# A change to a kernel

A Trainium2 kernel in raw Bass. Each change is traced through the code before it is run; then its result is given, and at the end why.

## The inputs

From the reference program:

~~~python
kernel_name = 'mk_xattn_ffn_d2_seqx_r4_3f2755'
~~~

The reference program's inputs, by name, type and shape:

~~~text
x: float32 [16, 128, 512]
ctx_2048: float32 [16, 128, 512]
L0_xattn_w_in: float32 [384, 128]
L0_xattn_b_in: float32 [384]
L0_xattn_w_out: float32 [128, 128]
L0_xattn_b_out: float32 [128]
L0_xattn_w_ct: float32 [128, 128]
L0_xattn_b_ct: float32 [128]
L0_ffn_weight1: bfloat16 [1408, 512]
L0_ffn_weight2: bfloat16 [1408, 512]
L0_ffn_weight3: bfloat16 [512, 1408]
L1_xattn_wq: float32 [512, 512]
L1_xattn_bq: float32 [512]
L1_xattn_wkv: float32 [1024, 512]
L1_xattn_bkv: float32 [1024]
L1_xattn_wp: float32 [512, 512]
L1_xattn_bp: float32 [512]
L1_ffn_gate_w: float32 [32, 512]
L1_ffn_bias: float32 [32]
L1_ffn_w_gate: float32 [32, 256, 512]
L1_ffn_w_up: float32 [32, 256, 512]
L1_ffn_w_down: float32 [32, 512, 256]
L1_ffn_sg: float32 [256, 512]
L1_ffn_su: float32 [256, 512]
L1_ffn_sd: float32 [512, 256]
~~~

## The kernel

This version passes the check below. Parts that the changes do not touch are left out, as marked.

~~~python
import math
from contextlib import ExitStack
import concourse.bass as bass
from concourse import mybir
ALU = mybir.AluOpType
ACT = mybir.ActivationFunctionType
AX = mybir.AxisListType
F32 = mybir.dt.float32
F16 = mybir.dt.float16
BF16 = mybir.dt.bfloat16
U32 = mybir.dt.uint32
P = 128
# ... lines 13 to 18 left out
QT = D // P
# ... lines 20 to 22 left out
KT = D // P
BLK = 64
WCOL = 3 * FF * D // P
# ... lines 26 to 49 left out
def phase_layer0_attention(nc, T, I):
    ctx = ExitStack()
    sb = lambda n, s, d: ctx.enter_context(nc.sbuf_tensor(n, s, d))
# ... lines 53 to 57 left out
    x, wn = T["x"], T["wn"]
# ... lines 59 to 65 left out
    bias = sb("bias0", [P, 5], F32)
# ... lines 67 to 84 left out
    ot = sb("o_t", [P, D], F32)
# ... lines 86 to 144 left out
    def ge(e, s, v):
        if not isinstance(v, int) or v > 0:
            e.wait_ge(s, v)
# ... lines 148 to 157 left out
    def chunk_cols(qt):
        lo, hi = max(0, qt * P - BAND), min(D, qt * P + P + BAND)
        return lo, hi, lo - (qt * P - BAND)
# ... lines 161 to 167 left out
    columns = lambda m: blocked(wn[:, bass.ds(m * CH, CH)])
# ... lines 169 to 171 left out
    MNB = MBLK // P
# ... lines 173 to 176 left out
    with nc.Block() as block:
        @block.sync
        def _(sp):
            load_x(sp, 0)
            sp.dma_start(w_in[:], I["w_in_t"].rearrange("e (c o) -> e c o", c=3)).then_inc(s_w, 16)
            sp.dma_start(bias[:, 0:3], I["b_in"]).then_inc(s_w, 16)
            sp.dma_start(bv_row[:], row(I["b_in_row"][2 * P:3 * P])).then_inc(s_w, 16)
            load_x(sp, 1)
            sp.dma_start(bias[:, 3:4], I["b_out"]).then_inc(s_wo, 16)
            sp.dma_start(bias[:, 4:5], I["b_ct"]).then_inc(s_wo, 16)
# ... lines 187 to 230 left out
        def _(pool):
# ... lines 232 to 243 left out
            def load_nf(m):
                src = I[("nf_w1", "nf_w2", "nf_w3")[m]]
                n = src.shape[1]
                pool.dma_start(wn[:, m * MCOL:(m + 1) * MCOL].rearrange("p (t n) -> p t n", n=n),
# ... lines 248 to 284 left out
        def _(act):
# ... lines 286 to 288 left out
            def root(lo, hi):
                act.wait_ge(s_mv, hi)
                act.activation(std[:, lo:hi], mv[:, lo:hi, 1:2], ACT.Sqrt, bias=T["eps"][:, 0:1]).then_inc(s_std, 1)
            root(0, 2)
            def first_part(i, b, k):
# ... lines 294 to 297 left out
                act.activation(parts[:, k, 0, :], G[k][:], ACT.Identity, bias=bias[:, k:k + 1]).then_inc(s_p1, 1)
# ... lines 299 to 301 left out
            def norm_x(i, b):
                ge(act, s_proj, 2 * i - 2)
                ge(act, s_vp, i - 1)
                act.activation(xn[:, b, :], x[:, i, :], ACT.Identity, bias=nmr[:, i, :], scale=rstd[:, i, :]).then_inc(s_xn, 1)
            def nf4_sign(m, g, k):
# ... lines 307 to 309 left out
                act.activation(above[:, g, k, :], lvl[:, g, :], ACT.Sign, bias=cut[:, k - NDV:k - NDV + 1]).then_inc(s_sg, 1)
            def exps(u, c):
# ... lines 312 to 314 left out
                act.activation(pt[:, c, :], SP[c % 2][:].rearrange("p a w -> p (a w)")[:, a:z], ACT.Exp, scale=D0 ** -0.5).then_inc(s_e, 1)
# ... lines 316 to 323 left out
            def relu(i):
                act.wait_ge(s_op, i + 1)
                ge(act, s_y, i)
                act.activation(ro[:], G[0][:], ACT.Relu, bias=bias[:, 3:4]).then_inc(s_ro, 1)
            def magnitudes(k):
# ... lines 329 to 332 left out
                act.activation(buf, blocked(wn[:, m * MCOL:(m + 1) * MCOL])[:, lo:hi, :], ACT.Abs).then_inc(s_abs, 1)
# ... lines 334 to 338 left out
            def square_sum(b):
                n = b - DVE_ROWS
                ge(act, s_rs2, n - 1)
                act.activation(unread[:, n % 2, :], x[:, b, :], ACT.Square, bias=negmean[:, b, :], accum_out=sqsum[:, b, :]).then_inc(s_rs2, 1)
# ... lines 343 to 361 left out
            act.activation(std[:, DVE_ROWS:NB], sqsum[:, DVE_ROWS:NB], ACT.Sqrt, scale=1.0 / D, bias=T["eps"][:, 0:1]).then_inc(s_std, 1)
# ... lines 363 to 402 left out
        def _(pe):
# ... lines 404 to 414 left out
            def smax(u, b, g, c):
                hp, qt = c // QT, c % QT
                lo, hi, off = chunk_cols(qt)
                m = M[c % 2]
                ge(pe, s_mx, 8 * u + c - 1)
                for k in range(2):
                    h = 4 * g + 2 * hp + k
                    mm = pe.matmul(m[:, k, off:off + hi - lo], qst[0:96, b, h, qt * P:qt * P + P],
# ... lines 423 to 427 left out
            def scores(u, b, g, c):
                kp, j = c // 4, c % 4
                h = 4 * g + j
                ge(pe, s_e, 8 * u + c - 1)
                s = SP[c % 2]
                a, z = kept(kp)
                pe.matmul(s[:].rearrange("p a w -> p (a w)")[:, a:z], identb[:],
                          mask[:].rearrange("p a w -> p (a w)")[:, a:z], start=True, stop=False)
                for k in range(2):
                    kt = 2 * kp + k
                    lo, hi, off = chunk_cols(kt)
                    mm = pe.matmul(s[:, k, off:off + hi - lo], kst[0:98, b, h, kt * P:(kt + 1) * P],
                                   qst[0:98, b, h, lo:hi], start=False, stop=(k == 1))
                mm.then_inc(s_s, 1)
            def pv(u, b, g, kp):
# ... lines 443 to 445 left out
                for k in range(2):
                    kt = 2 * kp + k
                    lo, hi, off = chunk_cols(kt)
                    for j in range(4):
                        mm = pe.matmul(O[32 * j:32 * j + 32, lo:hi], va[:, b, kt, 4 * g + j, :],
                                       pt[:, 4 * kp + j, k * WIN + off - kept(kp)[0]:k * WIN + off - kept(kp)[0] + hi - lo],
                                       start=(kt == 0), stop=(kt == QT - 1), skip_group_check=True)
# ... lines 453 to 470 left out
            def nf4_sum(m, g, ks):
# ... lines 472 to 476 left out
                for k in ks:
                    mm = pe.matmul(NF[:], ident16[:] if k < NDV else half16[:, k - NDV, :], above[:, g, k, :], start=(k == 0), stop=(k == NLV - 1), skip_group_check=True)
# ... lines 479 to 507 left out
            def body(j, i, b, first, last, final):
                for c in range(8):
# ... lines 510 to 519 left out
                    scores(2 * i, b, 0, c)
# ... lines 521 to 552 left out
                for c in range(8):
# ... lines 554 to 560 left out
                    scores(2 * i + 1, b, 1, c)
# ... lines 562 to 614 left out
        def _(dve):
# ... lines 616 to 636 left out
            def resid_part(i, k):
                dve.wait_ge(s_p1, 2 * i + k + 1)
                ge(dve, s_p3, 2 * i + k - 1)
                dve.scalar_tensor_tensor(out=resid[:, k, :], in0=G[k][:], scalar=bias[:, k:k + 1],
# ... lines 641 to 655 left out
            def take_max(u, g, c):
                hp, qt = c // QT, c % QT
                lo, hi, off = chunk_cols(qt)
                dve.wait_ge(s_smax, 8 * u + c + 1)
                if c == 0:
                    ge(dve, s_mT, u - 1)
                ge(dve, s_mx, 8 * u + c - 1)
                dve.nop(nofuse=True)
                for k in range(2):
                    at = 8 * hp + QT * k + qt
                    op = dve.tensor_tensor_reduce(masked[:, c % 2, k, off:off + hi - lo], M[c % 2][:, k, off:off + hi - lo], mask[:, k, off:off + hi - lo],
                                                  1.0, -3e38, ALU.add, ALU.max, mx[:, g, at:at + 1])
                op.then_inc(s_mx, 1)
# ... lines 669 to 692 left out
            def add_x(i):
                dve.wait_ge(s_ct, i + 1)
                dve.scalar_tensor_tensor(out=x[:, i, :], in0=G[1][:], scalar=bias[:, 4:5], in1=x[:, i, :],
# ... lines 696 to 709 left out
            def block_max(j):
# ... lines 711 to 715 left out
                dve.tensor_reduce(sc1[:, m * MNB + lo:m * MNB + hi], buf[:, :, 0:BLK // 8], AX.X, ALU.max).then_inc(s_am, 1)
# ... lines 717 to 721 left out
            def block_recip(lo, hi):
                at = slice(lo * MNB, hi * MNB)
                dve.wait_ge(s_am, 1 if lo == 0 else 5)
                chain(dve.tensor_scalar(rsc1[:, at], sc1[:, at], TINY, None, ALU.max))
                chain(dve.reciprocal(rsc1[:, at], rsc1[:, at]))
            def block_sums(lo, hi):
                dve.wait_ge(s_scr, 16 if lo == 0 else 32)
                dve.tensor_reduce(sums[0:SBP, lo:hi], sca[:, lo:hi].rearrange("p m s k -> p m (s k)"), AX.X, ALU.add).then_inc(s_sum, 1)
# ... lines 730 to 732 left out
            def block_scales(lo, hi):
# ... lines 734 to 738 left out
                chain(dve.tensor_reduce(t, a, AX.X, ALU.max, apply_absolute_value=True))
# ... lines 740 to 749 left out
            dve.tensor_reduce(sc1[:, 0:MNB], blocked(wn[:, 0:MCOL]), AX.X, ALU.max, apply_absolute_value=True).then_inc(s_am, 1)
# ... lines 751 to 754 left out
            for c in range(8):
                take_max(0, 0, c)
            max_parts(0, 0)
            for c in range(8):
                take_max(1, 1, c)
# ... lines 760 to 785 left out
            def body(j, i, b, first, last, final):
                second = isinstance(i, int) and i == 1
                for c in range(8):
                    if not final:
                        take_max(2 * i + 2, 0, c)
# ... lines 791 to 813 left out
                for c in range(8):
                    if not final:
                        take_max(2 * i + 3, 1, c)
# ... lines 817 to 852 left out
            dve.tensor_reduce(T["wmax"][:], rep[:, 0:2 * MBLK // P].rearrange("p (m k) -> p m k", m=2), AX.X, ALU.max,
# ... lines 854 to 859 left out
def attention_weights(nc, ctx, nat):
    sb = lambda n, s, d: ctx.enter_context(nc.sbuf_tensor(n, s, d))
    sem = lambda n: ctx.enter_context(nc.semaphore(n))
    return {
        "bank": ctx.enter_context(nc.psum_tensor("c_r0", [P, D], F32)),
# ... lines 865 to 871 left out
        "bqk": sb("c_bqk", [P, 2 * KT], F32),
        "bv": sb("c_bv", [P, D], F32),
        "bp": sb("c_bp", [P, D], F32),
        "wq_t": sb("c_wq_t", [P, KT, D], BF16),
        "mv": sb("c_mv", [P, NB, 2], F32),
        "std": sb("c_std", [P, NB, 1], F32),
        "rstd": sb("c_rstd", [P, NB, 1], F32),
        "s_w": sem("c_w"), "s_wr": sem("c_wrow_in"), "s_wch": sem("c_w_int"), "s_wi": sem("c_w_step"),
        "s_wT": sem("c_w_turn"), "s_wc": sem("c_w_copy"), "s_ctx": [sem("c_ctx0"), sem("c_ctx1")], "s_k": sem("c_k_mm"),
        "s_z": sem("c_zero"), "s_mv": sem("c_mv_done"), "s_std": sem("c_std_done"), "s_rstd": sem("c_rstd_done"),
    }
def load_attention_weights(sp, W, I):
    for m, name in enumerate(("wq", "wp")):
        sp.dma_start(W["nat"][:, m, :, :], I[name].rearrange("(o p) n -> p o n", p=P)).then_inc(W["s_w"], 16)
    sp.dma_start(W["kv"][:], I["wkv_t"].rearrange("(k p) n -> p k n", p=P)).then_inc(W["s_wr"], 16)
    sp.dma_start(W["bqk"][:, 0:KT], I["bq"]).then_inc(W["s_wr"], 16)
    sp.dma_start(W["bqk"][:, KT:2 * KT], I["bk"]).then_inc(W["s_wr"], 16)
    sp.dma_start(W["bv"][:], row(I["bv"])).then_inc(W["s_wr"], 16)
    sp.dma_start(W["bp"][:], row(I["bp"])).then_inc(W["s_wr"], 16)
CG = 2 * P
EARLY = NB - 4
def context_tiles(T):
# ... lines 894 to 900 stand in the diff
WEIGHT_PARTS = 9
def round_attention_weights(dve, W, ident, part):
    nat, s_wi = W["nat"], W["s_wi"]
    if part < 2:
        dve.wait_ge(W["s_w"], 32)
        dve.tensor_reduce(W["absmax"][:, part], nat[:, part], AX.X, ALU.max, apply_absolute_value=True).then_inc(s_wi, 1)
    elif part == 2:
        dve.wait_ge(s_wi, 2)
        dve.tensor_scalar(W["scale"][:], W["absmax"][:], 1.0 / 127.0, 1e-8, ALU.mult, ALU.max).then_inc(s_wi, 1)
        dve.wait_ge(s_wi, 3)
        dve.reciprocal(W["recip"][:], W["scale"][:]).then_inc(s_wi, 1)
    elif part < 5:
        m = part - 3
        dve.wait_ge(s_wi, 4)
        for t in range(KT):
            op = dve.tensor_scalar(nat[:, m, t, :], nat[:, m, t, :], W["recip"][:, m, t:t + 1], RND, ALU.mult, ALU.add)
        op.then_inc(s_wi, 1)
    elif part < 7:
        m = part - 5
        dve.wait_ge(s_wi, 5 + m)
        dve.tensor_scalar(W["int"][:, m], nat[:, m], -RND, None, ALU.add).then_inc(W["s_wch"], 1)
    elif part == 7:
# ... lines 923 to 927 left out
def phase_layer0_ffn(nc, T, I, W):
    ctx = ExitStack()
    sb = lambda n, s, d: ctx.enter_context(nc.sbuf_tensor(n, s, d))
# ... lines 931 to 934 left out
    x, wn, ident, identb, ones = T["x"], T["wn"], T["ident"], T["identb"], T["ones"]
# ... lines 936 to 968 left out
    def ge(e, s, val):
        if not isinstance(val, int) or val > 0:
            e.wait_ge(s, val)
# ... lines 972 to 1006 left out
    with nc.Block() as block:
# ... lines 1008 to 1013 left out
        def _(pool):
# ... lines 1015 to 1019 left out
            pool.memset(first_key_tiles(T), 0.0).then_inc(W["s_z"], 1)
        @block.tensor
        def _(pe):
# ... lines 1023 to 1030 left out
            for p, (what, n, _, _) in enumerate(order):
# ... lines 1032 to 1038 left out
                for t, (col, m, f) in enumerate(banks[n]):
                    mm = pe.transpose(bank16(PS[place(p)], BF16)[:, t * P:(t + 1) * P], wn[:, col:col + P], identb[:])
# ... lines 1041 to 1103 left out
        def _(act):
            copy = lambda d, s: act.activation(d, s, ACT.Copy)
            def root(gi):
                act.wait_ge(s_mv, GT * gi + GT)
                ge(act, s_rstd, 2 * gi)
                act.activation(std[:], mv[:, :, 1:2], ACT.Sqrt, bias=T["eps"][:, 0:1]).then_inc(s_std, 1)
            turned = 0
            for p, (what, n, _, _) in enumerate(order):
# ... lines 1112 to 1118 left out
                elif what == "x" and n % 2 == 0:
# ... lines 1120 to 1128 left out
            def body(g, last):
                for ft in range(FT):
# ... lines 1131 to 1133 left out
                    if ft == 4 and last:
                        act.wait_ge(W["s_mv"], 1)
                        act.activation(W["std"][:, 0:EARLY], W["mv"][:, 0:EARLY, 1:2], ACT.Sqrt, bias=T["eps"][:, 0:1]).then_inc(W["s_std"], 1)
# ... lines 1137 to 1145 left out
        def _(dve):
# ... lines 1147 to 1150 left out
            def rows(gi, t):
                return x[:, bass.ds(GT * gi + t, 1), :].rearrange("p o d -> p (o d)")
            def row_stats(gi, t):
                ge(dve, s_n, GT * gi)
                dve.bn_stats(stats[:, t, :], rows(gi, t)).then_inc(s_st, 1)
# ... lines 1156 to 1164 left out
            def split_rows(gi, t):
# ... lines 1166 to 1169 left out
                dve.tensor_scalar(xn[:, t % 2, :], rows(gi, t), mv[:, t, 0:1], rstd[:, t, :], ALU.subtract, ALU.mult).then_inc(s_n, 1)
# ... lines 1171 to 1177 left out
            dve.tensor_reduce(wm[:], PS[7][0:2, 0:P], AX.X, ALU.max).then_inc(s_wm, 1)
# ... lines 1179 to 1195 left out
            for p, (what, n, _, _) in enumerate(order):
# ... lines 1197 to 1201 left out
                elif what == "x" and n % 2 == 1:
# ... lines 1203 to 1212 left out
            def body(g, last):
                for ft in range(FT):
# ... lines 1215 to 1226 left out
                    else:
                        if ft < GT:
                            row_stats(g + 1, ft)
                        elif ft == GT + 1:
                            invert(g + 1)
                        elif ft > GT + 1 and ft < 2 * GT + 2:
# ... lines 1233 to 1238 left out
                for t in range(GT):
                    dve.scalar_tensor_tensor(out=rows(g, t), in0=O[t][:], scalar=hinv[:, 0:1], in1=rows(g, t),
                                             op0=ALU.mult, op1=ALU.add).then_inc(s_x2, 1)
                for t in range(0 if last else GT):
                    dve.wait_ge(s_x2, GT * g + GT + t + 1)
                    dve.bn_stats(T["stats"][:, bass.ds(GT * g + t, 1), :].rearrange("p o s -> p (o s)"), rows(g, t)).then_inc(s_st3, 1)
            groups(dve, body)
    ctx.close()
def phase_layer1_attention(nc, T, I, W):
    ctx = ExitStack()
    sb = lambda n, s, d: ctx.enter_context(nc.sbuf_tensor(n, s, d))
    sem = lambda n: ctx.enter_context(nc.semaphore(n))
    x, ident, identb, ones = T["x"], T["ident"], T["identb"], T["ones"]
    H, DH, SCALE = H1, D1, D1 ** -0.5
    GB = 2
    GN = GB * P
    NG = NB // GB
    w_int, w_s, diag, wkv, bqk, bv_row, bp_row = (W[k] for k in ("int", "scale", "diag", "kv", "bqk", "bv", "bp"))
    s_w, s_wr, s_wch = W["s_w"], W["s_wr"], W["s_wch"]
    wq_t, mv, std, rstd = (W[k] for k in ("wq_t", "mv", "std", "rstd"))
    wp_t = sb("c_wp_t", [P, KT, D], BF16)
    wp_row = sb("c_wp_row", [P, D], F32)
    ct = context_tiles(T)
    xn = sb("c_xn", [P, D], F32)
    am = sb("c_am", [P, 2], F32)
    rr = sb("c_rr", [P, 1], F32)
    xq = sb("c_xq", [P, 2, D], BF16)
    sxd = sb("c_sx_diag", [P, 2, P], F32)
    xqt = sb("c_xq_t", [P, KT, GN], BF16)
# ... lines 1268 to 1274 stand in the diff
    pr = sb("c_probs", [P, 2, 4, P], F32)
    sm = sb("c_sums", [P, 2, H], F32)
    pt = sb("c_probs_t", [P, 2, 4 * P], F32)
    oc = sb("c_o_t", [P, D], F32)
    rs = sb("c_o_recip", [P, H], F32)
    on = sb("c_o", [P, D], F32)
    oam = sb("c_o_am", [P, 2, 1], F32)
    orr = sb("c_o_rr", [P, 1], F32)
    oq = sb("c_oq", [P, D], BF16)
    oqt = sb("c_oq_t", [P, KT, P], BF16)
    od = sb("c_out", [P, D], F32)
    HL = NB - 4
    mvh = sb("c_next_mv", [P, HL, 2], F32)
    stdh = sb("c_next_std", [P, HL, 1], F32)
    rstdh = sb("c_next_rstd", [P, HL, 1], F32)
    ht = T["ht"]
    free_w = w_int[:].rearrange("p m t c -> p (m t c)").bitcast(F32)
    def next_rows(lo, hi):
        return free_k[:, lo * D:hi * D] if hi <= 8 else free_w[:, (lo - 8) * D:(hi - 8) * D]
    SB = [b[:].rearrange("p (j m) -> p j m", m=P) for b in T["gate_banks"]]
    TB = [ctx.enter_context(nc.psum_tensor(f"c_t{k}", [P, 4 * P], F32)) for k in range(2)]
    OB = ctx.enter_context(nc.psum_tensor("c_ob", [P, D], F32))
# ... lines 1297 to 1301 left out
    s_q, s_qs, s_qb, s_kc, s_v, s_vc = (sem(n) for n in
        ("c_q_mm", "c_q_scale", "c_q_bias", "c_k_copy", "c_v_mm", "c_v_copy"))
    s_S, s_nm, s_ex, s_T, s_pc, s_pv = (sem(n) for n in ("c_scores", "c_max", "c_exp", "c_p_turn", "c_p_copy", "c_pv"))
# ... lines 1305 to 1309 left out
    def ge(e, s, val):
        if not isinstance(val, int) or val > 0:
            e.wait_ge(s, val)
# ... lines 1313 to 1322 left out
    def k_at(ot):
        return (R[1], slice(0, GN)) if ot == 3 else (R[0], slice((ot % 2) * GN, (ot % 2 + 1) * GN))
# ... lines 1325 to 1327 left out
    with nc.Block() as block:
# ... lines 1329 to 1348 left out
        def _(pool):
            pool.wait_ge(s_xq, 2)
            pool.memset(kbd[1], 0.0).then_inc(s_z, 1)
# ... lines 1352 to 1363 left out
            pool.wait_ge(s_S, 4 * (NB - 2))
# ... lines 1365 to 1367 left out
        def _(pe):
# ... lines 1369 to 1374 left out
            def k_proj(g, par, ot):
                bank, at = k_at(ot)
# ... lines 1377 to 1379 left out
                elif ot == 2:
                    pe.wait_ge(s_vc, 2 * g + 2)
                elif ot == 3:
                    pe.wait_ge(s_xqc, 2 * g + 2)
                    pe.wait_ge(s_sxc, g + 1)
                for kt in range(KT):
                    mm = pe.matmul(bank[:, at], wkv[:, kt, ot * P:(ot + 1) * P], ct[:, par, kt, :],
                                   start=(kt == 0), stop=(kt == KT - 1))
                mm.then_inc(s_k, 1)
            def v_proj(g, par, bb, half):
# ... lines 1390 to 1394 left out
                for kt in (2 * half, 2 * half + 1):
                    mm = pe.matmul(R[1 - bb][:], ct[:, par, kt, bb * P:(bb + 1) * P], wkv[:, kt, D:2 * D],
                                   start=(kt == 0), stop=(kt == KT - 1), skip_group_check=True)
# ... lines 1398 to 1408 left out
            def sx_rows():
                for bb in range(GB):
# ... lines 1411 to 1419 left out
                    for kt in range(KT):
                        mm = pe.matmul(R[half][:, o * GN:(o + 1) * GN], wq_t[:, kt, ot * P:(ot + 1) * P], xqt[:, kt, :],
                                       start=(kt == 0), stop=(kt == KT - 1))
                mm.then_inc(s_q, 1)
            def piece(g, par, k):
                if k == 0:
                    k_proj(g, par, 0)
                    k_proj(g, par, 1)
                elif k == 1:
                    v_proj(g, par, 0, 0)
                elif k == 2:
                    v_proj(g, par, 0, 1)
                    v_proj(g, par, 1, 0)
                elif k == 3:
                    v_proj(g, par, 1, 1)
                    xq_turn(g, 0)
                elif k == 4:
                    xq_turn(g, 1)
                    sx_rows()
                    k_proj(g, par, 2)
                    k_proj(g, par, 3)
                elif k == 6:
# ... lines 1442 to 1451 stand in the diff
                for j in range(4):
                    mm = pe.transpose(TB[k % 2][:, j * P:(j + 1) * P], pr[:, k % 2, j, :], ident[:])
                mm.then_inc(s_T, 1)
            def pv(par, bb, ot):
                for j in range(4):
                    mm = pe.matmul(OB[32 * j:32 * j + 32, ot * P:(ot + 1) * P], v[:, par, bb, (4 * ot + j) * DH:(4 * ot + j + 1) * DH],
                                   pt[:, ot % 2, j * P:(j + 1) * P], start=True, stop=True, skip_group_check=True)
                mm.then_inc(s_pv, 1)
            def o_turn(i):
                pe.wait_ge(s_oc, i + 1)
                ge(pe, s_os, i)
                for t in range(KT):
                    mm = pe.transpose(R[2][:, t * P:(t + 1) * P], oc[:, t * P:(t + 1) * P], ident[:])
                mm.then_inc(s_on, 1)
            def oq_turn(i):
                pe.wait_ge(s_oq, i + 1)
                for t in range(KT):
                    mm = pe.transpose(bank16(R[2])[:, t * P:(t + 1) * P], oq[:, t * P:(t + 1) * P], identb[:])
                mm.then_inc(s_oqT, 1)
            def out(i):
                pe.wait_ge(s_oqc, i + 1)
                for t in range(KT):
                    mm = pe.matmul(R[2][:], oqt[:, t, :], wp_t[:, t, :], start=(t == 0), stop=(t == KT - 1))
                mm.then_inc(s_out, 1)
            def gate_part(it, ts):
                for t in ts:
                    pe.matmul(T["gate_banks"][it][:], T["shared"][2][1][:, t, it * P:(it + 1) * P], ht[:, t, 0:4 * P],
                              start=(t == 0), stop=False, skip_group_check=True)
# ... lines 1480 to 1485 left out
                for t in range(KT):
                    mm = pe.transpose(R[m % 2][:, t * P:(t + 1) * P], next_rows(m, m + 1)[:, t * P:(t + 1) * P], ident[:])
                mm.then_inc(s_ht, 1)
            v_proj(0, 0, 0, 0)
            v_proj(0, 0, 0, 1)
            for n in range(KT, 2 * KT):
                weight_turn(n)
            pe.wait_ge(s_wch, 3)
            for t in range(KT):
                mm = pe.matmul(R[2][:, t * P:(t + 1) * P], ones[:], diag[:, t, :], start=True, stop=True)
            mm.then_inc(s_wrow, 1)
            v_proj(0, 0, 1, 0)
            for k in range(3, 8):
                piece(0, 0, k)
            pe.wait_ge(s_wc, 2 * KT + 1)
            def body(g, par, first, last):
                for bb in range(GB):
                    i = 2 * g + bb
                    par1, bb1 = (par, 0) if bb == 1 else (1 - par, 1)
                    start = first and bb == 0
                    if bb == 0:
                        pe.wait_ge(s_kc, 4 * g + 4)
# ... lines 1508 to 1516 stand in the diff
                            turn(n - 1, 3)
                        if ot >= 2:
                            if ot == 2:
                                ge(pe, s_oc, i)
                            pe.wait_ge(s_pc, n - 1)
                            pv(par, bb, ot - 2)
                        elif not start:
                            pe.wait_ge(s_pc, n - 1)
                            pv(par1, bb1, ot + 2)
                        if not last:
                            piece(g + 1, 1 - par, 4 * bb + ot)
                        if ot == 0 and not start and not (first and bb == 1):
                            oq_turn(i - 2)
                        if ot == 1 and not start and not (first and bb == 1):
                            out(i - 2)
                        if ot == 2 and not start:
                            o_turn(i - 1)
                        if last and 4 * bb + ot >= 2:
                            for m in range(2):
                                next_turn(2 * (4 * bb + ot - 2) + m)
            pairs(pe, body)
            n = 4 * NB
# ... lines 1539 to 1545 left out
            o_turn(NB - 1)
            pe.wait_ge(s_sw, 64)
            pe.wait_ge(s_hc, 4)
            pe.wait_ge(s_ex, 4 * NB)
            gate_part(0, range(0, KT - 1))
            gate_part(1, range(0, 1))
            oq_turn(NB - 1)
            out(NB - 1)
            gate_part(1, range(1, KT - 1))
        @block.scalar
        def _(act):
            act.wait_ge(s_wr, 16 * 5)
            act.mul(bqk[:, 0:KT], bqk[:, 0:KT], SCALE).then_inc(s_std, 1)
            def weight_copy(n):
                m, t = n // KT, n % KT
                act.wait_ge(s_wT, n + 1)
                act.activation((wq_t, wp_t)[m][:, :, t * P:(t + 1) * P],
                               w_bank(n)[:, 0:D].rearrange("p (k c) -> p k c", c=P), ACT.Copy).then_inc(s_wc, 1)
            act.wait_ge(s_z, 1)
            act.wait_ge(s_std, 2)
            def k_copy(g, par, ot):
                bank, at = k_at(ot)
# ... lines 1568 to 1574 stand in the diff
            def xq_copy(g, bb):
                if bb == 0:
                    act.wait_ge(s_xqT, 2 * g + 1)
                else:
                    act.wait_ge(s_sx, g + 1)
                ge(act, s_q, 2 * g)
                act.activation(xqt[:, :, bb * P:(bb + 1) * P], bank16(R[1])[:, 0:D].rearrange("p (k c) -> p k c", c=P),
                               ACT.Copy).then_inc(s_xqc, 1)
            def sx_copy(g):
                ge(act, s_qs, 2 * g)
                act.activation(sx_row[:], R[1][:, GN:2 * GN], ACT.Copy).then_inc(s_sxc, 1)
            def q_bias(g, par, half):
                act.wait_ge(s_qs, 2 * g + half + 1)
                for o in range(2):
                    ot = 2 * half + o
                    op = act.activation(qt[:, par, ot, :], qs[:, o, :], ACT.Identity, bias=bqk[:, ot:ot + 1])
                op.then_inc(s_qb, 1)
            def piece(g, par, k):
                if k == 0:
                    k_copy(g, par, 0)
                elif k == 1:
                    k_copy(g, par, 1)
                elif k == 3:
                    xq_copy(g, 0)
                elif k == 4:
                    xq_copy(g, 1)
                    sx_copy(g)
                    if isinstance(g, int) and g == 0:
                        act.wait_ge(s_mv, 2)
                        act.activation(std[:, EARLY:NB], mv[:, EARLY:NB, 1:2], ACT.Sqrt, bias=T["eps"][:, 0:1]).then_inc(s_std, 1)
                    k_copy(g, par, 2)
                elif k == 5:
                    k_copy(g, par, 3)
            def o_copy(i):
                act.wait_ge(s_pv, 4 * i + 4)
                ge(act, s_on, i)
                act.activation(oc[:], OB[:], ACT.Copy).then_inc(s_oc, 1)
            def oq_copy(i):
                act.wait_ge(s_oqT, i + 1)
                ge(act, s_out, i)
                act.activation(oqt[:], bank16(R[2])[:, 0:D].rearrange("p (k c) -> p k c", c=P), ACT.Copy).then_inc(s_oqc, 1)
            for k in range(8):
                piece(0, 0, k)
                if k == 1:
                    for n in range(KT, 2 * KT):
                        weight_copy(n)
                    act.wait_ge(s_wrow, 1)
                    act.activation(wp_row[:], R[2][:], ACT.Copy).then_inc(s_wc, 1)
            q_bias(0, 0, 0)
            act.wait_ge(s_z, 2)
            def next_copy(m):
                act.wait_ge(s_ht, m + 1)
                act.activation(ht[:, :, m * P:(m + 1) * P], R[m % 2][:].rearrange("p (k c) -> p k c", c=P), ACT.Copy).then_inc(s_hc, 1)
            def body(g, par, first, last):
                for bb in range(GB):
                    i = 2 * g + bb
                    start = first and bb == 0
                    for ot in range(KT):
                        n = 4 * i + ot
                        if ot == 1 and not start and not (first and bb == 1):
# ... lines 1635 to 1653 stand in the diff
                            act.activation(stdh[:], mvh[:, :, 1:2], ACT.Sqrt, bias=T["eps"][:, 0:1]).then_inc(s_hsd, 1)
                        if last and 4 * bb + ot >= 2:
                            for m in range(2):
                                next_copy(2 * (4 * bb + ot - 2) + m)
            pairs(act, body)
            oq_copy(NB - 2)
            o_copy(NB - 1)
            oq_copy(NB - 1)
        @block.vector
        def _(dve):
            QS = 5
            def row_scale(g, bb):
                i = 2 * g + bb
                c0 = QS * i
                ge(dve, s_sx, g)
                ge(dve, s_xq, i)
                dve.tensor_scalar(xn[:], x[:, i, :], mv[:, i, 0:1], rstd[:, i, :], ALU.subtract, ALU.mult).then_inc(s_ch, 1)
                dve.wait_ge(s_ch, c0 + 1)
                dve.tensor_reduce(am[:, 0:1], xn[:], AX.X, ALU.max, apply_absolute_value=True).then_inc(s_ch, 1)
                dve.wait_ge(s_ch, c0 + 2)
                dve.tensor_scalar(am[:, 1:2], am[:, 0:1], 1.0 / 127.0, 1e-8, ALU.mult, ALU.max).then_inc(s_ch, 1)
                dve.wait_ge(s_ch, c0 + 3)
                dve.reciprocal(rr[:], am[:, 1:2]).then_inc(s_ch, 1)
# ... lines 1677 to 1687 left out
            def q_scale(g, half):
                dve.wait_ge(s_q, 2 * g + half + 1)
                dve.wait_ge(s_sxc, g + 1)
                ge(dve, s_qb, 2 * g + half)
                for o in range(2):
                    ot = 2 * half + o
                    op = dve.scalar_tensor_tensor(out=qs[:, o, :], in0=R[half][:, o * GN:(o + 1) * GN],
                                                  scalar=w_s[:, 0, ot:ot + 1], in1=sx_row[:], op0=ALU.mult, op1=ALU.mult)
                op.then_inc(s_qs, 1)
            def early_piece(g, par, k):
                if k == 3:
                    v_copy(g, par, 0)
                elif k == 4:
                    v_copy(g, par, 1)
            def late_piece(g, k):
                if k == 0:
                    row_scale(g, 0)
                elif k == 1:
                    row_round(g, 0)
                    row_scale(g, 1)
                elif k == 2:
                    row_round(g, 1)
# ... lines 1710 to 1718 stand in the diff
                dve.tensor_copy(pt[:, k % 2, :], TB[k % 2][:]).then_inc(s_pc, 1)
            OS = 4
            def o_norm(i, bb):
                c0 = OS * i
                dve.wait_ge(s_on, i + 1)
                ge(dve, s_om, i)
                dve.reciprocal(rs[:], sm[:, bb, :]).then_inc(s_rs, 1)
                dve.wait_ge(s_rs, i + 1)
                ge(dve, s_oq, i)
                dve.tensor_tensor(on[:].rearrange("p (h d) -> p h d", d=DH), R[2][:].rearrange("p (h d) -> p h d", d=DH),
                                  rs[:].rearrange("p (h o) -> p h o", o=1).broadcast_to((P, H, DH)), ALU.mult).then_inc(s_om, 1)
                dve.wait_ge(s_om, i + 1)
                dve.tensor_reduce(orr[:], on[:], AX.X, ALU.max, apply_absolute_value=True).then_inc(s_och, 1)
            def o_round(i, bb):
                c0 = OS * i
                dve.wait_ge(s_och, c0 + 1)
                ge(dve, s_os, i - 1)
                dve.tensor_scalar(oam[:, bb, :], orr[:], 1.0 / 127.0, 1e-8, ALU.mult, ALU.max).then_inc(s_och, 1)
                dve.wait_ge(s_och, c0 + 2)
                dve.reciprocal(orr[:], oam[:, bb, :]).then_inc(s_och, 1)
                dve.wait_ge(s_och, c0 + 3)
                dve.tensor_scalar(on[:], on[:], orr[:, 0:1], RND, ALU.mult, ALU.add).then_inc(s_och, 1)
# ... lines 1741 to 1756 left out
            row_scale(0, 0)
            row_round(0, 0)
            v_copy(0, 0, 0)
            row_scale(0, 1)
            row_round(0, 1)
            for b in range(EARLY, NB):
                dve.bn_stats(T["stats"][:, b, :], x[:, b, :]).then_inc(s_st4, 1)
            dve.wait_ge(s_st4, NB - EARLY)
            for b in range(EARLY, NB):
                op = dve.bn_aggr(mv[:, b, :], T["stats"][:, b, :])
            op.then_inc(s_mv, 1)
            v_copy(0, 0, 1)
            q_scale(0, 0)
            dve.wait_ge(s_std, 3)
            dve.reciprocal(rstd[:, EARLY:NB], std[:, EARLY:NB]).then_inc(s_rstd, 1)
            dve.wait_ge(s_rstd, 2)
            dve.wait_ge(s_wc, 2 * KT + 1)
            def body(g, par, first, last):
                for bb in range(GB):
                    i = 2 * g + bb
                    start = first and bb == 0
                    for ot in range(KT):
# ... lines 1779 to 1785 stand in the diff
                            early_piece(g + 1, 1 - par, 4 * bb + ot)
                        if ot == 0 and not start and not (first and bb == 1):
                            o_round(i - 2, bb)
                        if ot >= 1:
                            p_copy(n - 1, ot - 1)
                        elif not start:
                            p_copy(n - 1, 3)
                        if ot == 2 and not start and not (first and bb == 1):
                            add_x(i - 2)
                        if isinstance(g, int) and g == NG - 2 and bb == 1 and ot == 2:
                            dve.wait_ge(s_st, HL)
                            for b in range(HL):
                                op = dve.bn_aggr(mvh[:, b, :], T["stats"][:, b, :])
                            op.then_inc(s_hm, 1)
                        if not last:
                            late_piece(g + 1, 4 * bb + ot)
                        if ot == 3 and not start:
                            o_norm(i - 1, 1 - bb)
                        if last and bb == 0 and ot == 0:
                            dve.wait_ge(s_hsd, 1)
                            dve.reciprocal(rstdh[:], stdh[:]).then_inc(s_hr, 1)
            pairs(dve, body)
# ... lines 1808 to 1816 left out
def phase_layer1_moe(nc, T, I, out):
    ctx = ExitStack()
    sb = lambda n, s, d: ctx.enter_context(nc.sbuf_tensor(n, s, d))
    sem = lambda n: ctx.enter_context(nc.semaphore(n))
# ... lines 1821 to 1844 left out
    def ge(e, s, val):
        if not isinstance(val, int) or val > 0:
            e.wait_ge(s, val)
# ... lines 1848 to 1851 left out
    gwt, bias, sgu, sd = (dst for _, dst in T["shared"])
# ... lines 1853 to 1892 left out
    GB = T["gate_banks"]
# ... lines 1894 to 1900 left out
    XB = [b[:].rearrange("p (t c) -> p t c", t=2) for b in GB]
    LAST = YB + GB
    H2 = D // 2
    rows_of = [slice(0, S0), slice(0, S1)]
# ... lines 1905 to 1926 left out
    with nc.Block() as block:
        @block.gpsimd
        def _(pool):
# ... lines 1930 to 1949 left out
            def gather(e, buf, q):
                here = isinstance(e, int) and e < 4
                pool.wait_ge(s_lst, 5 * q + (3 if here else 5))
                if here:
                    at, at_pair = gidx[:, e:e + 1], gpair[:, e // 2:e // 2 + 1]
                else:
                    at, at_pair = gst[:, buf, 0:1], gsp[:, buf // 2, 0:1]
# ... lines 1957 to 1964 left out
                pool.indirect_dma_start(xg[:, buf, :], None, h_dram,
                                        bass.IndirectOffsetOnAxis(ap=at, axis=0)).then_inc(s_gt[buf], 16)
# ... lines 1967 to 1988 left out
            def body(q, first, build, last):
                if build:
                    quad_vals(q + 2)
                for k in range(4):
# ... lines 1993 to 1995 left out
                    elif not last:
# ... lines 1997 to 2032 left out
        def _(pe):
            def lists_half(q, half):
# ... lines 2035 to 2038 left out
                for tl in range(HT):
                    for jj in range(4):
                        mm = pe.matmul(LB[32 * jj:32 * jj + NV, 0:CAP], vq[:, half * HT + tl, jj, :], oh[:, half, tl, jj, :],
                                       start=(half == 0 and tl == 0), stop=(half == 1 and tl == HT - 1), skip_group_check=True)
                mm.then_inc(s_lm, 1)
            def lists_turn(q):
# ... lines 2045 to 2047 left out
                for k in range(2):
                    mm = pe.matmul(LTB[S1 * k:S1 * k + S1, 1, :], lsb[:, S0:CAP], ident[:], start=True, stop=True, skip_group_check=True)
                mm.then_inc(s_ltn, 1)
            def shared_gate(j, part=[(it, t) for it in range(IT) for t in range(KT)], skip=False):
                ge(pe, s_si, 2 * j)
                for it, t in part:
                    mm = pe.matmul(GB[it][:], sgu[:, t, it * P:(it + 1) * P], ht[:, t, j * GT:(j + 1) * GT],
                                   start=(t == 0), stop=(t == KT - 1), skip_group_check=skip)
# ... lines 2056 to 2063 left out
            def logits():
                pe.wait_ge(s_tc, 4)
                for t in range(KT):
                    for j in range(NG):
                        mm = pe.matmul(LB[NE * j:NE * j + NE, :], gwt[:, t, :], ht[:, t, j * GT:(j + 1) * GT],
                                       start=(t == 0), stop=(t == KT - 1), skip_group_check=True)
# ... lines 2070 to 2090 left out
            def count_earlier():
                pe.wait_ge(s_k, 7)
                pe.wait_ge(s_ch, MASKED)
                pe.matmul(LB[:], tri[:], maskb[:].rearrange("p b e -> p (b e)"), start=True, stop=False, skip_group_check=True)
                for b in range(NB - 1):
                    mm = pe.matmul(LB[:, (b + 1) * NE:], oneb[:], maskb[:, b:b + 1, :].broadcast_to((P, NB - 1 - b, NE)),
                                   start=False, stop=(b == NB - 2), skip_group_check=True)
# ... lines 2098 to 2130 left out
            def down(e, par):
                pe.wait_ge(s_wd[par], 8 * (e - par) + 16)
                pe.wait_ge(s_it, e + 1)
                for a in range(2):
# ... lines 2135 to 2138 left out
                    for it in range(IT):
                        if a == 0:
                            mm = pe.matmul(YB[0][:], it_[:, par, it, 0:S0], wd[:, par, it, :], start=(it == 0), stop=(it == IT - 1))
                        else:
                            for k in range(2):
                                mm = pe.matmul(YB[1][S1 * k:S1 * k + S1, 0:H2], it_[:, par, it, S0:CAP], wd[:, par, it, k * H2:(k + 1) * H2],
                                               start=(it == 0), stop=(it == IT - 1), skip_group_check=True)
# ... lines 2146 to 2166 left out
            def body(q, first, build, last):
                for k in range(4):
# ... lines 2169 to 2172 left out
                    elif not last:
# ... lines 2174 to 2190 left out
        def _(act):
            act.wait_ge(s_mv, 1)
            act.activation(std[:], mv[:, :, 1:2], ACT.Sqrt, bias=T["eps"][:, 0:1]).then_inc(s_std, 1)
# ... lines 2194 to 2199 left out
            act.activation(tmp[1][:], tmp[0][:], ACT.Exp, scale=-1.0).then_inc(s_act, 1)
            act.wait_ge(s_ch, 2)
            act.activation(tmp[2][:], tmp[0][:], ACT.Ln).then_inc(s_act, 1)
            def shared_silu(j):
                for it in range(IT):
                    act.wait_ge(s_g, 2 * j + it + 1)
                    ge(act, s_y, 4 * j - 4)
                    act.activation(si[:, j % 2, it, :], GB[it][:], ACT.Silu).then_inc(s_si, 1)
# ... lines 2208 to 2228 left out
            def weigh(e, par):
                for a in range(2):
# ... lines 2231 to 2236 left out
                    else:
                        for k in range(2):
                            part = slice(S1 * k, S1 * k + S1)
# ... lines 2240 to 2263 left out
        def _(dve):
# ... lines 2265 to 2294 left out
            def list_done(q):
# ... lines 2296 to 2307 left out
                for k in range(2):
                    lanes = slice(S1 * k, S1 * k + S1)
# ... lines 2310 to 2344 left out
            chain(dve.tensor_tensor(em[:], sc[:], bias[:].rearrange("p (o e) -> p o e", o=1).broadcast_to((P, NB, NE)), ALU.add))
# ... lines 2346 to 2359 left out
            chain(dve.tensor_reduce(den[:], sc[:], AX.X, ALU.add))
# ... lines 2361 to 2402 left out
            def body(q, first, build, last):
                for k in range(4):
# ... lines 2405 to 2416 left out
                    elif build and k == 2:
# ... lines 2418 to 2423 left out
def build(nc, I, out):
    with ExitStack() as ctx:
        sb = lambda n, s, d: ctx.enter_context(nc.sbuf_tensor(n, s, d))
        T = {
            "ctx": ctx,
            "x": sb("x_sb", [P, NB, D], F32),
            "ident": sb("ident", [P, P], F32),
            "identb": sb("identb", [P, P], BF16),
            "ones": sb("ones", [P, P], F32),
# ... lines 2433 to 2438 left out
        with nc.sbuf_tensor("nf4_w", [P, WCOL], BF16) as wn, ExitStack() as kept, ExitStack() as ahead:
            T["wn"] = wn
            phase_layer0_attention(nc, T, I)
            nat = kept.enter_context(nc.sbuf_tensor("c_wnat", [P, 2, KT, D], F32))
            T["gate_banks"] = [kept.enter_context(nc.psum_tensor(f"d_sg{k}", [P, D], F32)) for k in range(2)]
            W = attention_weights(nc, ahead, nat)
            phase_layer0_ffn(nc, T, I, W)
            T["ht"] = wn[:].bitcast(F32)[:, 0:KT * NB * P].rearrange("p (k t) -> p k t", k=KT)
# ... lines 2447 to 2455 left out
def host_layout(inp):
# ... lines 2457 to 2461 left out
    rows = np.concatenate([turn, P + turn, 2 * P + np.arange(P)])
    tiles = lambda w: c(w.transpose(0, 2, 1).reshape(w.shape[0], -1, P, w.shape[1]).transpose(0, 2, 1, 3))
    return {
        "x": c(a["x"]),
        "ctx": c(a["ctx_2048"]),
        "w_in_t": c(wi[rows].T),
        "b_in": c(bi[rows].reshape(3, P).T),
# ... lines 2469 to 2501 left out
~~~

## The check

Each version is built for the chip and then run in the instruction-level simulator with its race detector on. The run must end, and the outputs must be finite and agree with the reference within bounds. A version can fail by a data race, a semaphore race, a deadlock, NaN or inf, wrong values, a read of memory that it has not written, or a refusal by the build. The simulator fills memory that was never written with NaN and refuses most reads of bytes that still belong to an earlier tile.

## Change 1, to the kernel above

~~~diff
--- before.py
+++ after.py
@@ -894,7 +894,7 @@
     n = KT * 2 * 4 * P
     return T["wn"][:].bitcast(F32)[:, n:n + 2 * KT * CG].rearrange("p (a k t) -> p a k t", a=2, k=KT)
 def first_key_tiles(T):
-    return T["wn"][:].bitcast(F32)[:, 0:KT * 2 * 4 * P].rearrange("p (o b j c) -> p o b j c", o=KT, b=2, j=4)
+    return T["wn"][:].bitcast(F32)[:, 0:KT * 2 * 2 * P].rearrange("p (o b s c) -> p o b s c", o=KT, b=2, s=2)
 def load_context(sp, T, I, W, g, par):
     src = I["ctx_t"].rearrange("(k p) t -> p k t", p=P)
     sp.dma_start(context_tiles(T)[:, par, :, :], src[:, :, bass.ds(g * CG, CG)]).then_inc(W["s_ctx"][par], 16)
@@ -1268,7 +1268,7 @@
     sx_row = sb("c_sx_row", [P, GN], F32)
     qs = sb("c_q_scaled", [P, 2, GN], F32)
     qt = sb("c_q_t", [P, 2, KT, GN], F32)
-    kbd = [first_key_tiles(T), sb("c_k_diag", [P, KT, GB, 4, P], F32)[:]]
+    kbd = [first_key_tiles(T), sb("c_k_diag", [P, KT, GB, 2, P], F32)[:]]
     free_k = sb("c_next_rows", [P, 8 * D], F32)
     v = sb("c_v", [P, 2, GB, D], F32)
     nm = sb("c_negmax", [P, 2, 4], F32)
@@ -1442,10 +1442,15 @@
                     q_proj(g, 0)
                 elif k == 7:
                     q_proj(g, 1)
-            def scores(n, par, bb, ot):
-                ge(pe, s_ex, n - 1)
-                pe.matmul(SB[ot % 2][:], qt[:, par, ot, bb * P:(bb + 1) * P], kbd[par][:, ot, bb, :, :],
-                          start=True, stop=True).then_inc(s_S, 1)
+            def score_pair(n, par, bb, ot):
+                ge(pe, s_ex, n)
+                for o in range(2):
+                    for a in range(2):
+                        rows = slice(64 * a, 64 * a + 64)
+                        mm = pe.matmul(SB[a][:, 2 * o:2 * o + 2, :], qt[rows, par, ot + o, bb * P:(bb + 1) * P],
+                                       kbd[par][rows, ot + o, bb, :, :], start=True, stop=True, skip_group_check=True)
+                        if o == 1:
+                            mm.then_inc(s_S, 1)
             def turn(n, k):
                 pe.wait_ge(s_ex, n + 1)
                 ge(pe, s_pc, n - 1)
@@ -1508,9 +1513,10 @@
                         pe.wait_ge(s_vc, 2 * g + 2)
                     for ot in range(KT):
                         n = 4 * i + ot
-                        if bb == 0 and ot % 2 == 0:
-                            pe.wait_ge(s_qb, 2 * g + ot // 2 + 1)
-                        scores(n, par, bb, ot)
+                        if ot % 2 == 0:
+                            if bb == 0:
+                                pe.wait_ge(s_qb, 2 * g + ot // 2 + 1)
+                            score_pair(n, par, bb, ot)
                         if ot >= 1:
                             turn(n - 1, ot - 1)
                         elif not start:
@@ -1568,7 +1574,7 @@
                 act.wait_ge(s_k, 4 * g + max(ot + 1, 2))
                 for j in range(4):
                     rows = slice(32 * j, 32 * j + 32)
-                    op = act.activation(kbd[par][rows, ot, :, j, :],
+                    op = act.activation(kbd[par][rows, ot, :, j % 2, :],
                                         bank[rows, at].rearrange("p (b m) -> p b m", b=GB),
                                         ACT.Identity, bias=bqk[rows, KT + ot:KT + ot + 1])
                 op.then_inc(s_kc, 1)
@@ -1635,19 +1641,24 @@
                             oq_copy(i - 2)
                         if ot == 3 and bb == 1 and not last:
                             q_bias(g + 1, 1 - par, 0)
-                        act.wait_ge(s_nm, n + 1)
+                        if ot % 2 == 0:
+                            act.wait_ge(s_nm, n + 1)
                         ge(act, s_T, n - 1)
                         if ot == 0:
                             ge(act, s_rs, i - 1)
                         for j in range(4):
-                            op = act.activation(pr[:, ot % 2, j, :], SB[ot % 2][:, j, :], ACT.Exp, bias=nm[:, ot % 2, j:j + 1],
+                            if ot % 2 == 0 and j == 2:
+                                act.wait_ge(s_nm, n + 2)
+                            at = 2 * (ot % 2) + j % 2
+                            op = act.activation(pr[:, ot % 2, j, :], SB[j // 2][:, at, :], ACT.Exp, bias=nm[:, j // 2, at:at + 1],
                                                 accum_out=sm[:, bb, 4 * ot + j:4 * ot + j + 1])
                         op.then_inc(s_ex, 1)
-                        if ot == 0 and bb == 0:
+                        if ot == 1 and bb == 0:
                             q_bias(g, par, 1)
                         if ot == 1 and not start:
                             o_copy(i - 1)
-                        if not last:
+                        if ot % 2 == 1 and not last:
+                            piece(g + 1, 1 - par, 4 * bb + ot - 1)
                             piece(g + 1, 1 - par, 4 * bb + ot)
                         if isinstance(g, int) and g == NG - 2 and bb == 1 and ot == 3:
                             act.wait_ge(s_hm, 1)
@@ -1710,9 +1721,10 @@
                 elif k == 6:
                     q_scale(g, 0)
             def take_max(n, ot):
-                dve.wait_ge(s_S, n + 1)
-                ge(dve, s_ex, n - 1)
-                dve.tensor_reduce(nm[:, ot % 2, :], SB[ot % 2][:], AX.X, ALU.max, negate=True).then_inc(s_nm, 1)
+                ge(dve, s_ex, n)
+                for a in range(2):
+                    dve.wait_ge(s_S, n + a + 1)
+                    dve.tensor_reduce(nm[:, a, :], SB[a][:], AX.X, ALU.max, negate=True).then_inc(s_nm, 1)
             def p_copy(n, k):
                 dve.wait_ge(s_T, n + 1)
                 ge(dve, s_pv, n - 1)
@@ -1779,7 +1791,8 @@
                         n = 4 * i + ot
                         if ot == 2 and not start and not (first and bb == 1):
                             out_scale(i - 2, bb)
-                        take_max(n, ot)
+                        if ot % 2 == 0:
+                            take_max(n, ot)
                         if ot == 0 and bb == 0:
                             q_scale(g, 1)
                         if not last:
~~~

### Trace

1. Hunks in order.
 - `first_key_tiles`: region of `wn` shrinks from `KT*2*4*P` to `KT*2*2*P` floats, with two slots instead of four.
 - `kbd`: `c_k_diag` becomes `[P, KT, GB, 2, P]`.
 - `scores` becomes `score_pair`: four 64-row matmuls into `SB[0]` and `SB[1]`, two increments of `s_S`.
 - PE body: it calls `score_pair` on even `ot` only.
 - `k_copy`: slot `j` becomes `j % 2`.
 - Act body: waits on `s_nm` change, reads of `SB` and `nm` are re-indexed, `q_bias(g, par, 1)` moves from `ot == 0` to `ot == 1`, and pieces run two at a time after odd `ot`.
 - `take_max`: two reductions, one per bank, two increments of `s_nm`.
 - DVE body: `take_max` on even `ot` only.

2. Key tiles. KT is 4, so the region is 4*2*2*128 = 2048 floats. `context_tiles` still starts at `n = KT * 2 * 4 * P` = 4096, so there is no overlap. `pool.memset(first_key_tiles(T), 0.0)` and `pool.memset(kbd[1], 0.0)` cover exactly the new tiles. `k_copy` writes rows 0-31 slot 0, rows 32-63 slot 1, rows 64-95 slot 0, rows 96-127 slot 1. Within each 64-row half that is block diagonal, and the other blocks are the memset zeros. Every byte read has a writer.

3. Matmul legality and values. `qt[rows, ...]` is [64, 128] and `kbd[par][rows, ot+o, bb, :, :]` is [64, 2, 128]. Both start at partition 0 or 64, which are allowed row positions. The output is 256 fp32 columns within one bank. Head j of tile ot+o lands in `SB[j // 2]`, position 2*o + j%2. The exp reads `SB[j // 2][:, at, :]` with `at = 2 * (ot % 2) + j % 2`, and `nm[:, j // 2, at]`. The mapping agrees. For o = 1, `start=True` clears written-bits of the whole bank, but the o = 0 group is already complete and only its data matters. The Trainium skill's PSUM page says that the bits are cleared and not the data.

4. Could row tiles collide in a bank? Row half 0 writes only `SB[0]`, row half 64 only `SB[1]`. The PSUM page forbids different row tiles in one bank at once, and here the banks differ.

5. Reader order around the banks. For n = 0: `s_S` reaches 1 after (o=1, a=0) and 2 after (o=1, a=1). The Trainium skill's TensorE page has matmuls completing in program order, so 1 means all of `SB[0]` is written. DVE reduces `SB[0]` at 1 and `SB[1]` at 2. Act reads `SB[0]` after `s_nm` 1, and `SB[1]` only after `act.wait_ge(s_nm, n + 2)` at j = 2. The next pair and the next `take_max` both wait for `s_ex` >= n, so all exps of the earlier tiles have ended. No conflict is left here.
 Counts: each i yields 4 increments of `s_S` and of `s_nm`, as before, so `pool.wait_ge(s_S, 4 * (NB - 2))` keeps its meaning.

6. `q_bias(g, par, 1)` after the exps of ot = 1. PE needs `s_qb` 2g+2 at bb = 0, ot = 2. Act at n = 4i+1 needs `s_T` >= 4i, given by `turn(n - 1, 3)` at PE ot = 0. Its `s_qs` comes from DVE `q_scale(g, 1)` at ot = 0, whose `ge(dve, s_qb, 2g+1)` is met by `q_bias(g, 0)` earlier. For g = 0, i = 0 this goes through: `start` skips `oq_copy` and `o_copy`.

7. Act pieces delayed: does PE, at an even `ot`, need an act piece that now comes later? For i = 0, PE ot = 0 runs `piece(1, 1, 0)`: `k_proj` 0 and 1, whose waits are left out (lines 1377 to 1379). The copies come after act ot = 1, which needs from PE only the score pair and no turn (`s_T` >= 0). PE `piece` 2 at ot = 2 follows those. `piece` 3 on act still follows ot = 3, as before.

8. Now i = 1 (g = 0, bb = 1), ot = 0, n = 4. PE issues in this order:
 - `score_pair(4, ...)` after `s_ex` >= 4.
 - `turn(3, 3)`.
 - `pv(par1, bb1, ot + 2)`, which is the third pv of block 0, so `s_pv` becomes 3.
 - `piece(1, 1 - par, 4)`: `xq_turn(1, 1)`, `sx_rows()`, `k_proj(1, par, 2)`, `k_proj(1, par, 3)`.
 `k_proj` with ot = 3 waits `pe.wait_ge(s_xqc, 2 * g + 2)`, that is 4, and `pe.wait_ge(s_sxc, g + 1)`, that is 2.

 Which increments give them? `xq_copy` runs twice in the prologue (`s_xqc` = 2) and once as `piece(1, ..., 3)` after i = 0, ot = 3 (`s_xqc` = 3). The fourth, and the second `sx_copy`, are in act `piece(1, ..., 4)`.

9. Where is act `piece(1, ..., 4)` now? In act's body it runs under `if ot % 2 == 1 and not last`, as `piece(g + 1, 1 - par, 4 * bb + ot - 1)` with bb = 1, ot = 1. On that trip act first does the exps of n = 5 (`s_nm` 5 and 6 come from `take_max(4)`, and `s_T` >= 4 is met by `turn(3, 3)`), then `if ot == 1 and not start: o_copy(i - 1)`. Here `start` is false, so `o_copy(0)` runs: `act.wait_ge(s_pv, 4 * i + 4)` with i = 0, so `s_pv` >= 4.

 The fourth pv is PE's `pv(par1, bb1, ot + 2)` at i = 1, ot = 1, after PE has left ot = 0. PE cannot leave ot = 0 while `k_proj(1, par, 3)` waits for `s_xqc` 4.

 So PE waits for act's `xq_copy(1, 1)`, act waits in `o_copy(0)` for PE's pv at ot = 1, and both queues are in order. The cycle is closed. Could another instruction supply either count? `s_pv` is raised in the printed code by `pv` only, and `s_xqc` by `xq_copy` only.
 In the earlier version act ran piece 4 directly after the exps of ot = 0, ahead of `o_copy` at ot = 1, so the cycle was not there.

10. Remaining places. A middle block would have a second cycle: act's `oq_copy(i - 2)` at ot = 1 needs `oq_turn(i - 2)`, which PE issues after the piece at ot = 0. DVE has no route around either, since it does not raise these semaphores. The shrunk tiles only free space.

11. Weighing. Indexing, banks and counts of the paired scores hold. The moved act piece makes a circular wait between PE and act at i = 1, the second block of the first group. It depends on program order and not on timing, so it is met on every schedule. The waits hidden in left-out lines can add blocking but cannot remove the printed ones. The forecast is a deadlock, with PE stuck at `s_xqc` >= 4 and act at `s_pv` >= 4.

Verdict before the run: it deadlocks (chance of passing: 3 in 100).

### Result

The version deadlocked.

~~~text
DeadlockException: Deadlock detected!
simulate(): machine quiescent with 6 timeline(s) still parked — deadlock:
  Core 0: PE waits for ACT, ACT waits for PE.
  The program has branches, so an instruction said to be still to come may never run.
  Core 0: PE is stuck at I-6393 (EventSemaphore, just before kernel.py:1386): c_xq_copy (Sem221) is 3 and must be >= 4. ACT I-7782 (Activation, kernel.py:1587) would add 1, but comes 2 instructions after I-7779, where ACT is stuck; 8 more instructions would add to it.
  Core 0: ACT is stuck at I-7779 (Activation, kernel.py:1617): c_pv (Sem235) is 3 and must be >= 4. PE I-6408 (Matmult, kernel.py:1462) would add 1, but comes 13 instructions after I-6393, where PE is stuck; 44 more instructions would add to it.
  Core 0: PL is stuck at I-13088 (FusedRegOps, just before kernel.py:1358): c_xq_done (Sem219) is 4 and must be >= 5. DVE I-8578 (TensorScalarPtr, kernel.py:1695) would add 1, but comes 36 instructions after I-8517, where DVE is stuck; 7 more instructions would add to it.
  Core 0: SP is stuck at I-13082 (FusedRegOps, just before kernel.py:900): c_k_mm (Sem185) is 7 and must be >= 8. PE I-6397 (Matmult, kernel.py:1386) would add 1, but comes 4 instructions after I-6393, where PE is stuck; 16 more instructions would add to it.
  Core 0: DVE is stuck at I-8517 (EventSemaphore, just before kernel.py:1731): c_p_turn (Sem233) is 4 and must be >= 5. PE I-6403 (Matmult, kernel.py:1458) would add 1, but comes 9 instructions after I-6393, where PE is stuck; 43 more instructions would add to it.
~~~

## Trying a fix

Step 9 found it: PE at `c_xq_copy` 3 of 4, ACT in `o_copy(0)` at `c_pv` 3 of 4. The even-numbered act piece must again precede the next tile's `o_copy`; step 10's `oq_copy` cycle needs the same. Pairing of scores can stay.

~~~diff
--- before.py
+++ after.py
@@ -1658,6 +1658,5 @@
                         if ot == 1 and not start:
                             o_copy(i - 1)
-                        if ot % 2 == 1 and not last:
-                            piece(g + 1, 1 - par, 4 * bb + ot - 1)
+                        if not last:
                             piece(g + 1, 1 - par, 4 * bb + ot)
                         if isinstance(g, int) and g == NG - 2 and bb == 1 and ot == 3:
~~~

Act runs piece 4 right after the exps of ot = 0, so `s_xqc` reaches 4 and PE goes on to the fourth pv; `oq_copy` likewise follows the piece at ot = 0. PE's wait for `s_ex` >= n is met by exps that precede the odd act piece. The risk is `q_bias(g, par, 1)`, which now follows piece 0, against waits in left-out lines, or a fault of the paired scores hidden so far. Both look unlikely, since `s_qb` is needed only at ot = 2. Chance of passing: 88 in 100.

The patched version passed the check.

The run confirms that act's piece after each `ot` ends the cycle with the paired scores kept; a chip did not run it. The batching of pieces is given up, for the key copies too. The forecast's "`s_qb` is needed only at ot = 2" is too wide for the semaphore, which PE and DVE's `q_scale(g, 1)` also wait for at `ot` = 0 when `bb` = 0, but those waits are for 2g + 1. For the count 2g + 2, which `q_bias(g, par, 1)` brings, it holds in the printed lines. The forecast guessed at left-out waits.

## Why change 1 failed

The rule: with in-order queues, two engines hang when each waits for a count that only a later instruction of the other raises. It is in the code, and the Trainium skill's page "Debugging Trainium Hangs" supports it: an unsatisfiable set of semaphore waits hangs. Before the change, act's piece of `ot` 0 stood ahead of `o_copy`, and that order protected these lines. A chip would hang (not run).

The trace in hindsight. Steps 8 and 9 decided it, and both hold. Step 7 leaned on left-out waits in `k_proj`; the run got past that place, since `c_k_mm` had reached 7, so the doubt is settled for g = 1. Step 10's second cycle, `oq_copy(i - 2)` against `oq_turn(i - 2)`, is real in the printed code for later bb = 1 blocks but was never reached; in the patched version the piece at ot 0 precedes `oq_copy`, so it is absent there. The paired scores of steps 3 to 5 fit the patched version, which keeps them and passes.

To carry over. When calls on one in-order engine are deferred or batched past a wait, list the semaphores those calls raise, and check whether another engine waits for one of them before it issues what satisfies the wait now in front.
